# A change to a kernel

A Trainium2 kernel in raw Bass. Each change is traced through the code before it is run; then its result is given, and at the end why.

## The inputs

From the reference program:

~~~python
kernel_name = 'mk_seq_preln_d1_jaxref_r4_e22d92'
~~~

The reference program's inputs, by name, type and shape:

~~~text
L0_attn_x: float32 [4, 2048, 256]
L0_attn_mask: int32 [4, 512]
L0_attn_Wq: float32 [256, 256]
L0_attn_bq: float32 [256]
L0_attn_Wk: float32 [256, 256]
L0_attn_bk: float32 [256]
L0_attn_Wv: float32 [256, 256]
L0_attn_bv: float32 [256]
L0_attn_Wo: float32 [256, 256]
L0_attn_bo: float32 [256]
L0_ffn_router_w: float32 [8, 256]
L0_ffn_w1: float32 [8, 512, 256]
L0_ffn_b1: float32 [8, 512]
L0_ffn_w2: float32 [8, 256, 512]
L0_ffn_b2: float32 [8, 256]
~~~

## The kernel

This version passes the check below. Parts that the changes do not touch are left out, as marked.

~~~python
import math
from contextlib import ExitStack
import concourse.bass as bass
from concourse import mybir
F32, F16, BF16 = mybir.dt.float32, mybir.dt.float16, mybir.dt.bfloat16
I32, U32 = mybir.dt.int32, mybir.dt.uint32
ACT = mybir.ActivationFunctionType
ALU = mybir.AluOpType
AX = mybir.AxisListType
P = 128
B, S, D = 4, 2048, 256
H, HD = 16, 16
E, F = 8, 512
T = B * S
C = 128
STEPS = S // C
KC = D // P
VC = HD + 1
HC = H // KC
PAIRS = H // 2
STACK = 3 * 2 * HD
FC = F // P
MT = 256
# ... lines 24 to 33 left out
ROW = D + 4
TOKEN, PROB1, PROB2, FIRST = range(D, ROW)
WS = 16.0
# ... lines 37 to 40 left out
C_POW, C_LN, C_PAD = 280, 284, 285
PADS = 2 * (E + 1)
C_TOKEN, C_END = C_PAD + PADS, C_PAD + PADS + STEPS * B
# ... lines 44 to 66 left out
def build(nc, x, wqkvo, bqk, bv, bo, rw, w1, b1, w2, b2, cf, ch, cb, out):
    qk_dram = nc.dram_tensor("qk_parts", (2, 2, 4, P, B * C), F16, kind="Internal").ap()
    xg_dram = nc.dram_tensor("expert_in", (ROWS, ROW), F32, kind="Internal").ap()
    x_steps = x.rearrange("(b i p) d -> i p b d", b=B, p=C)
    out_steps = out[0:T].rearrange("(b i p) d -> i p b d", b=B, p=C)
    with ExitStack() as ctx:
        def sem(name):
            return ctx.enter_context(nc.semaphore(name))
# ... lines 75 to 79 left out
        was = sb("was", [P, 2, 4, KC, D], F16)
        cfs = sb("cfs", [P, C_END], F32)
# ... lines 82 to 86 left out
        pads = sb("pads", [P, 2, ROW], F32)
        dummy_token = sb("dummy_token", [P, 2 * E], F32)
        att = ExitStack()
        kst = sb("kst", [P, 2, PAIRS, B * C], F16, att)
        qst = sb("qst", [P, 2, PAIRS, 2, B * C], F16, att)
# ... lines 92 to 96 left out
        qkhl = sb("qkhl", [P, 2, 2 * KC, B * C], F16, att)
# ... lines 98 to 104 left out
        xs = sb("xs", [P, B, D], F32, att)
        xr = sb("xr", [P, 2, B, D], F32, att)
        st1 = sb("st1", [P, B, 6], F32, att)
        mv1 = sb("mv1", [P, B, 3], F32, att)
        ve1 = sb("ve1", [P, B], F32, att)
        rs1 = sb("rs1", [P, B], F32, att)
        sh1 = sb("sh1", [P, B], F32, att)
        st2 = sb("st2", [P, B, 6], F32, att)
# ... lines 113 to 115 left out
        xn = sb("xn", [P, B, D], F32, att)
        xT = sb("xT", [P, 2, KC, B * C], F16, att)
        et = sb("et", [P, 2, B * C], F32, att)
        lt = sb("lt", [P, 2, B * C], F32, att)
        kn = sb("kn", [P, B, D], F32, att)
        state = sb("state", [P, B, KC, HC * VC], F32, att)
# ... lines 122 to 128 left out
        lg = sb("lg", [P, B, E], F32, att)
# ... lines 130 to 169 left out
        pF = [ps("pF0"), ps("pF1")]
# ... lines 171 to 175 left out
        ident = cfs[:, C_IDENT:C_IDENT + P]
        block_mask = cbs[:, B_BLOCK:B_END]
        ident16 = cbs[:, B_IDENT:B_IDENT + P]
        mask16 = cbs[:, B_MASK:B_MASK + C].unsqueeze(1).to_broadcast([P, 4, C])
        route_bank = lambda c, b: [pR, pS[0], pS[1], pF[0]][b] if c == STEPS + 1 else pR
        route_copy = lambda c, b: xn[:, b] if c == STEPS + 1 else xn2T[:, b % 2].rearrange("p k n -> p (k n)")
        score_bank = lambda front, n: (pS + pF)[n] if not front else pS[n % 2]
        LOGITS, POS, COUNT = KC * C, KC * C + B * E, KC * C + 2 * B * E
        consts_in = sem("consts_in")
        cf_in = sem("cf_in")
        CONSTS = 16 * 7
        passed = {nc.vector.engine: sem("passed_dve"), nc.gpsimd.engine: sem("passed_pool")}
        raw_in = sem("raw_in")
        w1_in, w1_hi, w1_lo = sem("w1_in"), sem("w1_hi"), sem("w1_lo")
        wsplit_hi = sem("wsplit_hi")
        wsplit_lo = sem("wsplit_lo")
# ... lines 192 to 198 stand in the diff
        ln1_sh = sem("ln1_sh")
        ln2_st, ln2_mv, ln2_ve, ln2_rs = sem("ln2_st"), sem("ln2_mv"), sem("ln2_ve"), sem("ln2_rs")
        xn_done, xr_in, xr_done = sem("xn_done"), sem("xr_in"), sem("xr_done")
        xT_ps, xT_hi, xT_lo = sem("xT_ps"), sem("xT_hi"), sem("xT_lo")
        qk_ps, qk_neg, qk_lin, qk_f = sem("qk_ps"), sem("qk_neg"), sem("qk_lin"), sem("qk_f")
        qk_hi, qk_lo, q_out, k_out = sem("qk_hi"), sem("qk_lo"), sem("q_out"), sem("k_out")
        stack_in = [sem("stack_in0"), sem("stack_in1")]
        v_ps, v_done, v_hi, v_lo = sem("v_ps"), sem("v_done"), sem("v_hi"), sem("v_lo")
        kn_ps, kn_done = sem("kn_ps"), sem("kn_done")
# ... lines 208 to 243 left out
        which, meta, y_biased, y_done = sem("which"), sem("meta"), sem("y_biased"), sem("y_done")
# ... lines 245 to 284 left out
        def feature_rows(m, par):
            return qf[:, par, m] if m < 2 else kf[:, m - 2]
# ... lines 287 to 290 left out
        def _(sp):
            sp.dma_start(xs[:], x_steps[0]).then_inc(x_in, 16)
            sp.dma_start(cfs[:], cf).then_inc(cf_in, 16)
            sp.dma_start(bqks[:], bqk).then_inc(consts_in, 16)
            sp.dma_start(chs[:], ch).then_inc(consts_in, 16)
            sp.dma_start(bvs[:], bv.partition_broadcast(P)).then_inc(consts_in, 16)
            sp.dma_start(bos[:], bo.partition_broadcast(P)).then_inc(consts_in, 16)
            sp.dma_start(rws[:], rw.rearrange("(k p) e -> p k e", p=P)).then_inc(consts_in, 16)
            sp.dma_start(b1s[:], b1).then_inc(consts_in, 16)
            sp.dma_start(w1raw[:], w1[:, 0:F]).then_inc(w1_in, 16)
            def body(j, c, front=True, back=True):
# ... lines 302 to 310 stand in the diff
                if fr:
# ... lines 312 to 323 stand in the diff
                        elif t == 0:
                            sp.wait_ge(wsplit_lo, 4)
                            sp.wait_ge(qst_zero, 2)
                        for part in range(3):
                            if t == 1:
                                src = rows[1, part // 2].rearrange("(a r) n -> r a n", r=2 * HD)
                                sp.dma_start(kst[2 * HD * part:2 * HD * (part + 1), par], src).then_inc(stack_in[par], 16)
                                continue
                            src = rows[0, part % 2].rearrange("(a e d) n -> e d a n", e=2, d=HD)
                            for e in range(2):
                                r0 = 2 * HD * part + HD * e
                                sp.dma_start(qst[r0:r0 + HD, par, :, e], src[e]).then_inc(stack_in[par], 16)
                if fr and nx:
                    sp.wait_ge(w1_lo, i + 1)
                    sp.dma_start(w1raw[:], w1[:, bass.ds(i * F + F, F)]).then_inc(w1_in, 16)
                if c == 2:
                    sp.wait_ge(pads_set, 3)
                    for n in range(E):
                        sp.dma_start(xg_dram[DUMMY + n * MT:DUMMY + (n + 1) * MT].rearrange("(s p) d -> p s d", p=P),
                                     pads[:]).then_inc(pads_out, 16)
                        sp.dma_start(out[T + (n + 1) * MT:T + (n + 2) * MT].rearrange("(s p) d -> p s d", p=P),
                                     pads[:, :, 0:D]).then_inc(spare_out, 16)
                if c == 3:
                    sp.wait_ge(pads_out, 16 * E)
                    with nc.allow_non_contiguous_dma("one number per row"):
                        sp.dma_start(xg_dram[DUMMY:ROWS, TOKEN:TOKEN + 1].rearrange("(s p) d -> p (s d)", p=P),
                                     dummy_token[:]).then_inc(pads_out, 16)
# ... lines 351 to 359 left out
            for e in range(E):
                row = sp.value_load(tails_i[0:1, e:e + 1], min_val=0, max_val=ROWS - MT)
                sp.dma_start(xg_dram[bass.ds(row, MT)].rearrange("(s p) d -> p s d", p=P), pads[:]).then_inc(tail_out, 16)
            sp.wait_ge(tab, TAB)
            def load(j, c):
# ... lines 365 to 377 left out
                for h, row in enumerate(rows):
                    part = xg[:, c % 2, h:h + 1] if is_split(j, c) else xg[:, c % 2]
                    sp.dma_start(part, xg_dram[bass.ds(row, size), :].rearrange("(s p) d -> p s d", p=P)).then_inc(xg_in[c % 2], 16)
            tiles(sp, load, 0)
        @block.tensor
        def _(pe):
            def split3(out, lhs, rhs, n, parts=((0, 0), (0, 1), (1, 0)), low_wait=None):
                terms = [(a, b_, k) for a, b_ in parts for k in range(n)]
                for t, (a, b_, k) in enumerate(terms):
                    if low_wait and t == 2 * n:
                        pe.wait_ge(*low_wait)
                    mm = nc.tensor.matmul(out, lhs(a, k), rhs(b_, k), start=(t == 0), stop=(t == len(terms) - 1))
                return mm
            def body(j, c, front=True, back=True):
                i, _ = front_of(j, c)
                s, _ = front_of(j, c - 1)
                r, _ = front_of(j, c - 2)
                q, _ = front_of(j, c - 3)
                fr, bk, ro, sc = front and real(j, c), back and real(j, c - 1), real(j, c - 2), real(j, c - 3)
# ... lines 397 to 402 stand in the diff
                    if c >= 1:
                        pe.wait_ge(v_done, 2 * i - 1 + k)
                    for b in range(B):
                        mm = nc.tensor.transpose(pF[k][:, b * C:(b + 1) * C], xn[:, b, k * P:(k + 1) * P], ident)
                    mm.then_inc(xT_ps, 1)
                def project(m):
# ... lines 409 to 411 left out
                    if m >= 2:
                        pe.wait_ge(qk_lin, 4 * i + m - 1)
# ... lines 414 to 416 left out
                    split3(pF[m % 2][:], lambda a, k: was[:, a, w, k, k0:k0 + P], lambda a, k: xT[:, a, k], KC,
                           ((0, 0), (1, 0), (0, 1)), (xT_lo, 2 * i + 2) if m == 0 else None).then_inc(qk_ps, 1)
                def values(n):
                    pe.wait_ge(qk_lin, 4 * i + 3 + n)
                    if c == 0 and n == 0:
                        pe.wait_ge(wsplit_lo, 4)
                    for b in (2 * n, 2 * n + 1):
                        mm = split3(pF[n][:, (b % 2) * D:(b % 2 + 1) * D], lambda a, k: xT[:, a, k, b * C:(b + 1) * C],
                                    lambda a, k: was[:, a, 2, k], KC)
                    mm.then_inc(v_ps, 1)
                def k_rows(n):
                    if n == 0:
                        pe.wait_ge(qk_f, 4 * s + 4)
# ... lines 430 to 433 left out
                    for b in (2 * n, 2 * n + 1):
                        for k in range(KC):
                            c0 = (b % 2) * D + k * P
                            mm = nc.tensor.transpose(pU[:, c0:c0 + P], kf[:, k, b * C:(b + 1) * C], ident)
                    mm.then_inc(kn_ps, 1)
                def scores(b, n):
# ... lines 440 to 442 left out
                    if not fr and b == 0 and n >= 2:
                        pe.wait_ge(v_done, min(2 * (c + 1), 2 * STEPS))
# ... lines 445 to 448 left out
                    for e in range(2):
                        pr = 2 * n + e
                        mm = nc.tensor.matmul(o[:, e * 2 * C:(e + 1) * 2 * C], kst[0:STACK, sp_, pr, b * C:(b + 1) * C],
# ... lines 452 to 454 left out
                def attend(b):
# ... lines 456 to 467 left out
                    for h in range(H):
                        for a, b_ in ((0, 0), (0, 1), (1, 0)):
                            mm = nc.tensor.matmul(pO[:, h * VC:(h + 1) * VC], ahl[:, b % 2, a, h * C:(h + 1) * C],
# ... lines 471 to 476 left out
                    for k in range(KC):
                        mm = nc.tensor.matmul(pU[:, k * HC * VC:(k + 1) * HC * VC], kn[:, b, k * P:(k + 1) * P],
                                              v[:, sp_, b, k * HC:(k + 1) * HC].rearrange("p h c -> p (h c)"), start=True, stop=True)
                    mm.then_inc(u_ps, 1)
                def out_transpose(s, b):
                    g = 4 * s + b
                    pe.wait_ge(at_done, g + 1)
                    for k in range(KC):
                        mm = nc.tensor.transpose(pA[:, k * C:(k + 1) * C], at[:, k * P:(k + 1) * P], ident)
                    mm.then_inc(aT_ps, 1)
                def out_project(s, b):
# ... lines 488 to 491 left out
                    split3(pA[:, D:2 * D], lambda a, k: aT[:, a, k], lambda a, k: was[:, a, 3, k], KC).then_inc(wo_ps, 1)
                def route_transpose(b):
# ... lines 494 to 497 left out
                    for k in range(KC):
                        mm = nc.tensor.transpose(route_bank(c, b)[:, k * C:(k + 1) * C], xn2[:, c % 2, b, k * P:(k + 1) * P], ident)
                    mm.then_inc(xn2T_ps, 1)
                def route_logits(b):
                    g = 4 * r + b
                    pe.wait_ge(xn2T_done, g + 1)
                    for k in range(KC):
                        mm = nc.tensor.matmul(pR[:, LOGITS + b * E:LOGITS + (b + 1) * E],
                                              route_copy(c, b)[:, k * C:(k + 1) * C], rws[:, k],
                                              start=(k == 0), stop=(k == KC - 1))
                    mm.then_inc(lg_ps, 1)
                def route_positions():
# ... lines 510 to 514 left out
                        nc.tensor.matmul(o[:, d * E:], chs[:, H_ONES:H_ONES + P],
                                         cnt[:, 0:B - d].rearrange("p b e -> p (b e)"), start=False, stop=False,
                                         skip_group_check=True)
                    for d in range(B):
# ... lines 519 to 527 stand in the diff
                    out_transpose(r, 3)
                if bk:
                    scores(0, 1)
                if turn_k:
# ... lines 532 to 541 left out
                if fr:
# ... lines 543 to 547 left out
                if fr:
# ... lines 549 to 603 left out
                if fr:
                    values(1)
                if bk:
                    out_transpose(s, 2)
# ... lines 608 to 614 stand in the diff
                def hidden_layer():
                    p1 = (c + 1) % 2
                    experts = [pe.value_load(table[0:1, 1, bass.ds(n, 1)], min_val=0, max_val=E - 1) for n in slots(j, c + 1)]
                    width = P if is_split(j, c + 1) else MT
# ... lines 619 to 623 left out
                    for f in range(FC):
                        for h, e in enumerate(experts):
                            c0 = h * P
                            mm = split3(hidden[p1][f // 2][:, (f % 2) * MT + c0:(f % 2) * MT + c0 + width],
                                        lambda a, k: w1s[:, a, bass.ds(e * KC + k, 1), f * P:(f + 1) * P].rearrange("p e f -> p (e f)"),
                                        lambda a, k: gT[:, p1, a, k * MT + c0:k * MT + c0 + width], KC)
                        if f % 2:
                            mm.then_inc(h_ps, 1)
                def turn():
# ... lines 633 to 635 left out
                    for k in range(KC):
                        for s in range(halves(j, c + 2)):
                            mm = nc.tensor.transpose(rows_T[c % 2][:, k * MT + s * P:k * MT + (s + 1) * P],
                                                     xg[:, c % 2, s, k * P:(k + 1) * P], ident)
                    mm.then_inc(gt_ps, 1)
                def second_layer():
# ... lines 642 to 647 left out
                    for s in range(halves(j, c)):
                        e = experts[s % len(experts)]
                        mm = split3(y_bank[c % 2][:, s * D:(s + 1) * D], lambda a, f: ghl[:, c % 2, a, f, s * P:(s + 1) * P],
                                    lambda a, f: w2s[:, a, bass.ds(e, 1), f].rearrange("p e d -> p (e d)"), FC)
                    mm.then_inc(y_ps, 1)
# ... lines 653 to 665 left out
        def _(act):
            raw = kst[:].bitcast(F32).rearrange("p a b c -> p (a b c)")[:, 0:4 * KC * D]
            act.dma_start(cbs[:], cb).then_inc(consts_in, 16)
            act.dma_start(raw.rearrange("p (w n) -> p w n", w=4 * KC),
                          wqkvo.rearrange("w (k p) n -> p (w k) n", p=P)).then_inc(raw_in, 16)
            def normalise(i, half, first=False):
                if half == 0:
                    act.wait_ge(x_in, 16 * i + 16)
                    act.wait_ge(ln1_sh, i + 1)
                    if not first:
# ... lines 676 to 689 stand in the diff
                r, _ = front_of(j, c - 2)
                q, _ = front_of(j, c - 3)
                fr, bk, ro, sc = front and real(j, c), back and real(j, c - 1), real(j, c - 2), real(j, c - 3)
                turn_k, nx = front and real(j, c - 1), front and real(j, c + 1)
                par = c % 2
                def kn_rows(n):
                    act.wait_ge(kn_ps, 2 * s + 1 + n)
                    if c >= 2:
                        act.wait_ge(u_ps, 4 * s)
                    nc.scalar.activation(kn[:, 2 * n:2 * n + 2].rearrange("p b d -> p (b d)"), pU[:], ACT.Copy).then_inc(kn_done, 1)
                def score_hi(b, n):
# ... lines 701 to 704 left out
                    nc.scalar.activation(ahl[:, b % 2, 0, n * 4 * C:(n + 1) * 4 * C], score_bank(fr, n)[:], ACT.Relu).then_inc(sc_hi, 1)
                def x_hi(k):
                    act.wait_ge(xT_ps, 2 * i + k + 1)
                    if c >= 1:
                        act.wait_ge(v_ps, 2 * i)
                    nc.scalar.activation(xT[:, 0, k], pF[k][:], ACT.Copy).then_inc(xT_hi, 1)
                def feature_in(m):
                    act.wait_ge(qk_ps, 4 * i + m + 1)
                    if not (c == 0 and m < 2):
                        act.wait_ge(qk_f, 4 * i + m - 1)
                    e_, l_ = et[:, m % 2], lt[:, m % 2]
                    nc.scalar.activation(e_, pF[m % 2][:], ACT.Relu, bias=negb[:, m:m + 1], scale=-1.0 / WS).then_inc(qk_neg, 1)
                    nc.scalar.activation(l_, pF[m % 2][:], ACT.Relu, bias=linb[:, m:m + 1], scale=QS / WS).then_inc(qk_lin, 1)
                def feature_exp(m):
                    e_ = et[:, m % 2]
                    act.wait_ge(qk_neg, 8 * i + 2 * m + 1)
                    nc.scalar.activation(e_, e_, ACT.Exp, bias=cfs[:, C_LN:C_LN + 1], scale=-1.0).then_inc(qk_neg, 1)
                def feature(m):
                    feature_in(m)
                    feature_exp(m)
                def qk_high(m):
                    act.wait_ge(qk_f, 4 * i + m + 1)
# ... lines 727 to 733 stand in the diff
                    nc.scalar.activation(vhl[:, par, 0].rearrange("p b n -> p (b n)"),
                                         v[:, par].rearrange("p b h c -> p (b h c)"), ACT.Copy).then_inc(v_hi, 1)
                def row_copy(b):
# ... lines 737 to 740 left out
                    nc.scalar.activation(route_copy(c, b), route_bank(c, b)[:, 0:KC * C],
                                         ACT.Copy).then_inc(xn2T_done, 1)
                def out_hi(s, b):
# ... lines 744 to 756 stand in the diff
                    out_hi(r, 3)
                if bk:
                    score_hi(0, 1)
# ... lines 760 to 763 left out
                    nc.scalar.activation(one_exp[:, :, 1], pd[:, 0], ACT.Exp).then_inc(top_exp, 1)
                if c == STEPS + 1:
                    w2_high(0)
# ... lines 767 to 772 stand in the diff
                    score_hi(0, 2)
                if fr:
                    feature_exp(0)
# ... lines 776 to 778 left out
                if fr:
# ... lines 780 to 784 left out
                if fr:
# ... lines 786 to 789 left out
                if fr:
# ... lines 791 to 798 left out
                if c == 1 and not front:
                    w1_high()
                if fr:
                    feature(3)
                    qk_high(2)
                if bk:
# ... lines 805 to 810 stand in the diff
                    score_hi(2, 1)
                if ro:
                    row_copy(2)
# ... lines 814 to 818 left out
                if bk:
                    score_hi(2, 3)
                if bk:
# ... lines 822 to 828 stand in the diff
                    score_hi(3, 3)
# ... lines 830 to 839 stand in the diff
                                     w2raw[:, n * W2E:(n + 1) * W2E].rearrange("p e f d -> p (e f d)"), ACT.Copy,
                                     scale=WS).then_inc(w2_hi, 1)
            iterations(act, body)
            for n in range(2, W2Q):
                w2_high(n)
            def tile(j, c):
                t, _ = front_of(j, c)
                p1 = (c + 1) % 2
                def gelus():
                    experts = [act.value_load(table[0:1, 1, bass.ds(n, 1)], min_val=0, max_val=E - 1) for n in slots(j, c + 1)]
# ... lines 850 to 852 left out
                    for f in range(FC):
                        act.wait_ge(h_ps, 2 * t + 3 + f // 2)
                        for h, e in enumerate(experts):
                            c0 = (f % 2) * MT + h * P
                            nc.scalar.activation(g[:, p1, f, h * P:h * P + width], hidden[p1][f // 2][:, c0:c0 + width], ACT.Gelu,
                                                 bias=b1s[:, bass.ds(e * FC + f, 1)], scale=1.0 / WS).then_inc(gelu, 1)
                def rows_high():
# ... lines 860 to 863 left out
                    nc.scalar.activation(gT[:, c % 2, 0].rearrange("p (k n) -> p k n", k=KC)[:, :, 0:n],
                                         rows_T[c % 2][:].rearrange("p (k n) -> p k n", k=KC)[:, :, 0:n], ACT.Copy).then_inc(gt_hi, 1)
# ... lines 866 to 871 left out
                if is_tile(j, c + 1):
# ... lines 873 to 876 left out
                    nc.scalar.activation(ghl[:, p1, 0, :, 0:n], g[:, p1, :, 0:n], ACT.Copy).then_inc(g_hi, 1)
            act.wait_ge(tab, TAB)
            tiles(act, tile)
# ... lines 880 to 886 stand in the diff
            for par in range(2):
                V.memset(v[:, par].rearrange("p b h c -> p (b h) c")[:, :, HD:VC], 1.0).then_inc(ones_set, 1)
            def norm_moments(i, st, mv, ve, sems):
                dve.wait_ge(sems[0], 4 * i + 4)
                carry_wait(dve)
                for b in range(B):
                    V.bn_aggr(mv[:, b, 0:2], st[:, b]).then_inc(sems[1], 1)
                dve.wait_ge(sems[1], 4 * i + 4)
                V.tensor_reduce(ve[:], mv[:, :, 1:3], AX.X, ALU.add).then_inc(sems[2], 1)
            def stats2(s, b):
                dve.wait_ge(x1_done, 4 * s + b + 1)
                V.bn_stats(st2[:, b], x1[:, b]).then_inc(ln2_st, 1)
            def norm1_stats(i):
                dve.wait_ge(x_in, 16 * i + 16)
                for b in range(B):
                    V.bn_stats(st1[:, b], xs[:, b]).then_inc(ln1_st, 1)
            def norm1_shift(i, first=False):
                dve.wait_ge(ln1_rs, i + 1)
                if not first:
                    dve.wait_ge(xn_done, 4 * i)
                V.scalar_tensor_tensor(sh1[:], mv1[:, :, 0], -1.0, rs1[:], ALU.mult, ALU.mult).then_inc(ln1_sh, 1)
            def body(j, c, front=True, back=True):
# ... lines 909 to 912 left out
                fr, bk, ro, sc = front and real(j, c), back and real(j, c - 1), real(j, c - 2), real(j, c - 3)
                nx = front and real(j, c + 1)
                par, sp_, rp, qp = c % 2, (c - 1) % 2, c % 2, (c - 3) % 2
                def score_lo(b, n):
                    dve.wait_ge(sc_hi, 16 * s + 4 * b + n + 1)
                    cols = slice(n * 4 * C, (n + 1) * 4 * C)
                    V.scalar_tensor_tensor(ahl[:, b % 2, 1, cols], score_bank(fr, n)[:], 0.0, ahl[:, b % 2, 0, cols], ALU.max,
                                           ALU.subtract).then_inc(sc_lo, 1)
                def x_lo(k):
                    dve.wait_ge(xT_hi, 2 * i + k + 1)
                    V.tensor_tensor(xT[:, 1, k], pF[k][:], xT[:, 0, k], ALU.subtract).then_inc(xT_lo, 1)
# ... lines 924 to 963 left out
                def values(n):
                    dve.wait_ge(v_ps, 2 * i + 1 + n)
                    if c >= 2 and n == 0:
                        dve.wait_ge(u_ps, 4 * (i - 1))
                    V.scalar_tensor_tensor(v[:, par, 2 * n:2 * n + 2, :, 0:HD],
                                           pF[n][:].rearrange("p (b h c) -> p b h c", b=2, h=H), 1.0 / WS,
                                           bvs[:].rearrange("p (h c) -> p h c", h=H).unsqueeze(1).to_broadcast([P, 2, H, HD]),
                                           ALU.mult, ALU.add).then_inc(v_done, 1)
# ... lines 972 to 976 left out
                def router():
# ... lines 978 to 987 left out
                    V.scalar_tensor_tensor(pd[:, 0], mx[:, :, 1], 1.0, mx[:, :, 0], ALU.mult, ALU.subtract).then_inc(top_gap, 1)
                    link(r, ins)
                    link(r, V.tensor_reduce(ixf[:], ix[:, :, 0:2].unsqueeze(3), AX.X, ALU.add))
                    link(r, V.tensor_tensor(oh[:].rearrange("p b t e -> p (b t) e"),
                                            cfs[:, C_IOTA8:C_IOTA8 + E].unsqueeze(1).to_broadcast([P, 2 * B, E]),
                                            ixf[:].rearrange("p b t -> p (b t)").unsqueeze(2).to_broadcast([P, 2 * B, E]), ALU.is_equal))
                    V.tensor_tensor(cnt[:], oh[:, :, 0], oh[:, :, 1], ALU.add).then_inc(cnt_done, 1)
                def row_data():
                    links[0] = 5
                    V.tensor_reduce(xn2[:, qp, :, TOKEN], cfs[:, bass.ds(q * B + C_TOKEN, B)].unsqueeze(2), AX.X, ALU.add)
                    V.tensor_reduce(xn2[:, qp, :, FIRST], ixf[:, :, 0:1], AX.X, ALU.add)
                    dve.wait_ge(top_exp, q + 1)
                    link(q, V.tensor_reduce(pd[:, 1], one_exp[:], AX.X, ALU.add))
                    link(q, V.reciprocal(pd[:, 2], pd[:, 1]))
                    V.tensor_reduce(xn2[:, qp, :, PROB1], pd[:, 2].unsqueeze(2), AX.X, ALU.add)
                    V.scalar_tensor_tensor(xn2[:, qp, :, PROB2], pd[:, 2], 1.0, one_exp[:, :, 1], ALU.mult, ALU.mult)
                def router_slots():
# ... lines 1005 to 1007 left out
                    link(q, V.tensor_tensor(pos[:], pR[:, POS:POS + B * E].rearrange("p (b e) -> p b e", b=B),
                                            base[:].unsqueeze(1).to_broadcast([P, B, E]), ALU.add))
                    link(q, V.tensor_tensor(sel[:], oh[:], pos[:].unsqueeze(2).to_broadcast([P, B, 2, E]), ALU.mult))
                    if c >= 5:
                        dve.wait_ge(scat_out[qp], 128 * qh)
                    with nc.allow_low_precision("whole numbers below 2**24"):
# ... lines 1014 to 1029 stand in the diff
                    out_lo(r, 3)
                    residual(r, 2, c % 2)
                if bk:
                    score_lo(0, 1)
# ... lines 1034 to 1039 left out
                if ro and c != STEPS:
                    norm_moments(r, st2, mv2, ve2, (ln2_st, ln2_mv, ln2_ve))
# ... lines 1042 to 1091 left out
                if nx:
                    norm_moments(i + 1, st1, mv1, ve1, (ln1_st, ln1_mv, ln1_ve))
                if fr:
                    values(0)
                if bk:
                    residual(s, 1, sp_)
                if nx:
                    norm1_shift(i + 1)
# ... lines 1100 to 1105 left out
                    score_lo(3, 3)
                if fr:
                    values(1)
                if bk:
# ... lines 1110 to 1124 stand in the diff
            dve.wait_ge(cf_in, 16)
            dve.wait_ge(consts_in, CONSTS)
            V.tensor_copy(base[:], cfs[:, C_CAPS:C_CAPS + E]).then_inc(base_set, 1)
            V.tensor_scalar(negb[:], bqks[:], -1.0, None, ALU.mult).then_inc(bias_prep, 1)
            V.tensor_scalar(linb[:], bqks[:], QS, None, ALU.mult).then_inc(bias_prep, 1)
            raw = kst[:].bitcast(F32).rearrange("p a b c -> p (a b c)")[:, 0:4 * KC * D].rearrange("p (w k n) -> p w k n", w=4, k=KC)
            def attention_weight(w):
# ... lines 1132 to 1138 stand in the diff
                V.scalar_tensor_tensor(lot(w2s[:, 1, n * W2E:(n + 1) * W2E]), lot(w2raw[:, n * W2E:(n + 1) * W2E]), WS,
                                       lot(w2s[:, 0, n * W2E:(n + 1) * W2E]), ALU.mult, ALU.subtract).then_inc(w2_lo, 1)
            iterations(dve, body)
            done = [0]
            def chain(ins):
                done[0] += 1
                ins.then_inc(tab, 1)
                dve.wait_ge(tab, done[0])
            V.tensor_copy(tails_i[:], base[0:1]).then_inc(tail_done, 1)
            V.memset(upto_pair[:, 0:1], 0.0)
            chain(V.tensor_tensor(tiles_f[:, 0], base[:], cfs[:, C_CAPS:C_CAPS + E], ALU.subtract))
            chain(V.tensor_scalar(tiles_i[:, 0], tiles_f[:, 0], float(P - 1), None, ALU.add))
# ... lines 1151 to 1154 left out
            tri = cfs[:, C_TRI8:C_TRI8 + E * E].rearrange("p (a b) -> p a b", a=E)
            chain(V.tensor_tensor(upto, tiles_f[:, 2].unsqueeze(1).to_broadcast([P, E, E]), tri, ALU.mult))
            chain(V.tensor_reduce(upto_pair[:, 1:1 + E], upto, AX.X, ALU.add))
# ... lines 1158 to 1196 left out
            def tile(j, c):
                t, th = front_of(j, c)
                if is_tile(j, c + 2):
# ... lines 1200 to 1202 left out
                    V.tensor_tensor(*low_high, ALU.subtract).then_inc(gt_lo, 1)
                if is_tile(j, c + 1):
# ... lines 1205 to 1207 left out
                    V.tensor_tensor(ghl[:, p1, 1, :, 0:n], g[:, p1, :, 0:n], ghl[:, p1, 0, :, 0:n], ALU.subtract).then_inc(g_lo, 1)
                if is_tile(j, c + 2):
# ... lines 1210 to 1221 left out
                    V.tensor_copy(row_token[:, bass.ds(t + 2, 1), 0:n].rearrange("p t s -> p (t s)"), xg[:, c % 2, 0:n, TOKEN])
                    dve.wait_ge(which, which_of(j, c + 2))
                    V.tensor_tensor(row_prob[:, bass.ds(t + 2, 1), 0:n].rearrange("p t s -> p (t s)"), either[:, 0, 0:n], either[:, 1, 0:n],
                                    ALU.add).then_inc(meta, 1)
                if is_tile(j, c):
                    experts = [dve.value_load(table[0:1, 1, bass.ds(n, 1)], min_val=0, max_val=E - 1) for n in slots(j, c)]
# ... lines 1228 to 1232 left out
                    for h, e in enumerate(experts):
                        rows, n = (slice(h, h + 1), 1) if is_split(j, c) else (slice(0, 2), 2)
                        V.scalar_tensor_tensor(yt[:, c % 2, rows], y_bank[c % 2][:].rearrange("p (s d) -> p s d", s=2)[:, rows], 1.0 / WS,
                                               b2s[:, bass.ds(e, 1)].to_broadcast([P, n, D]), ALU.mult, ALU.add).then_inc(y_biased, 1)
                    dve.wait_ge(y_biased, biased_of(j, c))
                    for s in range(halves(j, c)):
                        weight = row_prob[:, bass.ds(t, 1), s:s + 1].rearrange("p t s -> p (t s)")
                        V.tensor_scalar(yt[:, c % 2, s], yt[:, c % 2, s], weight, None, ALU.mult).then_inc(y_done, 1)
            tiles(dve, tile)
# ... lines 1242 to 1251 stand in the diff
            def body(j, c, front=True, back=True):
                i, _ = front_of(j, c)
                s, _ = front_of(j, c - 1)
                r, _ = front_of(j, c - 2)
                q, qh = front_of(j, c - 3)
                fr, bk, ro, sc = front and real(j, c), back and real(j, c - 1), real(j, c - 2), real(j, c - 3)
                nx = front and real(j, c + 1)
                par, sp_, qp = c % 2, (c - 1) % 2, (c - 3) % 2
                def feature(m):
                    pool.wait_ge(qk_neg, 8 * i + 2 * m + 2)
                    pool.wait_ge(qk_lin, 4 * i + m + 1)
                    if c >= 2 and m == 0:
                        pool.wait_ge(o_ps, 4 * (i - 1))
                    if c >= 1 and m == 2:
                        pool.wait_ge(kn_ps, 2 * i)
                    G.tensor_tensor(feature_rows(m, par), et[:, m % 2], lt[:, m % 2], ALU.add).then_inc(qk_f, 1)
                def low(m):
                    pool.wait_ge(qk_hi, 4 * i + m + 1)
                    G.tensor_tensor(qkhl[:, m // 2, KC + m % KC], feature_rows(m, par), qkhl[:, m // 2, m % KC], ALU.subtract).then_inc(qk_lo, 1)
                def state_add(b):
# ... lines 1272 to 1274 left out
                    sb_ = state[:, b].rearrange("p k n -> p (k n)")
                    G.tensor_tensor(sb_, sb_, ut[:, b % 2], ALU.add).then_inc(state_new, 1)
                def scatter(b):
                    if b == 0:
                        pool.wait_ge(slot_done, q + 1)
                        carry_wait(pool)
# ... lines 1281 to 1292 stand in the diff
                    rstd(r, ve2, rs2, ln2_ve, ln2_rs)
                if fr:
                    feature(1)
# ... lines 1296 to 1304 stand in the diff
                    feature(3)
                    low(2)
                    low(3)
                if nx and c >= 2:
                    rstd(i + 1, ve1, rs1, ln1_ve, ln1_rs)
# ... lines 1310 to 1315 left out
                if fr and c >= 2:
                    add_bo(i, c)
                if sc:
                    scatter(2)
                if bk:
# ... lines 1321 to 1327 stand in the diff
                if c == 2:
# ... lines 1329 to 1337 stand in the diff
                t, _ = front_of(j, c)
                if not is_tile(j, c):
                    return
                if not is_split(j, c):
                    even, odd = [pool.value_load(settled[0:1, n, bass.ds(t - SPLIT, 1)], min_val=added_of(0, SPLIT - 2 + n),
# ... lines 1343 to 1347 left out
                elif c >= 2:
# ... lines 1349 to 1351 left out
                G.tensor_copy(to_token[:, c % 2, 0:n], row_token[:, bass.ds(t, 1), 0:n].rearrange("p t s -> p (t s)")).then_inc(token_copy, 1)
# ... lines 1353 to 1355 left out
                elif c >= 1:
# ... lines 1357 to 1360 left out
                for s in range(n):
                    if is_split(j, c) and s:
                        pool.wait_ge(added[c % 2], added_of(j, c) - 16)
                    G.indirect_dma_start(out, bass.IndirectOffsetOnAxis(ap=to_token[:, c % 2, s:s + 1], axis=0), yt[:, c % 2, s],
                                         None, compute_op=ALU.add).then_inc(added[c % 2], 16)
# ... lines 1366 to 1399 left out
~~~

## The check

Each version is built for the chip and then run in the instruction-level simulator with its race detector on. The run must end, and the outputs must be finite and agree with the reference within bounds. A version can fail by a data race, a semaphore race, a deadlock, NaN or inf, wrong values, a read of memory that it has not written, or a refusal by the build. The simulator fills memory that was never written with NaN and refuses most reads of bytes that still belong to an earlier tile.

## Change 1, to the kernel above

~~~diff
--- before.py
+++ after.py
@@ -192,7 +192,7 @@
         bias_prep = sem("bias_prep")
         ones_set = sem("ones_set")
         zero_set = sem("zero_set")
-        qst_zero = sem("qst_zero")
+        qst_zero, zero_col, pow_set = sem("qst_zero"), sem("zero_col"), sem("pow_set")
         pads_set, pads_out, spare_out = sem("pads_set"), sem("pads_out"), sem("spare_out")
         x_in = sem("x_in")
         ln1_st, ln1_mv, ln1_ve, ln1_rs = sem("ln1_st"), sem("ln1_mv"), sem("ln1_ve"), sem("ln1_rs")
@@ -302,9 +302,10 @@
                 i, _ = front_of(j, c)
                 r, _ = front_of(j, c - 2)
                 fr, ro, nx = front and real(j, c), real(j, c - 2), front and real(j, c + 1)
-                for n in range(0 if c == 1 else 2 if c == 0 else 1 if nx else 0):
-                    sp.wait_ge(xn_done, 4 * (i + n) + 4)
-                    sp.dma_start(xs[:], x_steps[bass.ds(i + n + 1, 1)].rearrange("i p b d -> p (i b) d")).then_inc(x_in, 16)
+                lead = fr and c < 2
+                if nx:
+                    sp.wait_ge(xn_done, 4 * i + 4)
+                    sp.dma_start(xs[:], x_steps[bass.ds(i + 1, 1)].rearrange("i p b d -> p (i b) d")).then_inc(x_in, 16)
                 if ro:
                     sp.wait_ge(x1_done, 4 * r + 4)
                     sp.dma_start(out_steps[bass.ds(r, 1)].rearrange("i p b d -> p (i b) d"), x1[:]).then_inc(x1_out, 16)
@@ -312,12 +313,18 @@
                     par = c % 2
                     sp.dma_start(xr[:, par], x_steps[bass.ds(i, 1)].rearrange("i p b d -> p (i b) d")).then_inc(xr_in, 16)
                     rows = qk_dram[par].rearrange("t (h k) p n -> t h (k p) n", h=2)
-                    for t, sent in enumerate((q_out, k_out)):
+                    def send(t, sent):
                         sp.wait_ge(qk_hi, 4 * i + 2 * t + 2)
                         sp.wait_ge(qk_lo, 4 * i + 2 * t + 2)
                         if c >= 2 and t == 0:
                             sp.wait_ge(stack_in[par], 144 * (j + c // 2))
                         sp.dma_start(qk_dram[par, t].rearrange("m p n -> p m n"), qkhl[:, t]).then_inc(sent, 16)
+                    if lead:
+                        send(0, q_out)
+                        send(1, k_out)
+                    for t, sent in enumerate((q_out, k_out)):
+                        if not lead:
+                            send(t, sent)
                         sp.wait_ge(sent, 16 * i + 16)
                         if t == 0 and c >= 2:
                             sp.wait_ge(sc_ps, 16 * (i - 1))
@@ -397,6 +404,15 @@
                 turn_k = front and real(j, c - 1)
                 par, sp_ = c % 2, (c - 1) % 2
                 first_s, first_r = c == 1, c == 2
+                def first_transposes():
+                    if c >= 1:
+                        pe.wait_ge(v_done, 2 * i)
+                    for b in range(B):
+                        pe.wait_ge(xn_done, 4 * i + b + 1)
+                        for k in range(KC):
+                            mm = nc.tensor.transpose(pF[k][:, b * C:(b + 1) * C], xn[:, b, k * P:(k + 1) * P], ident)
+                            if b == B - 1:
+                                mm.then_inc(xT_ps, 1)
                 def x_transposes(k):
                     if k == 0:
                         pe.wait_ge(xn_done, 4 * i + 4)
@@ -519,9 +535,13 @@
                         mm = nc.tensor.matmul(pR[:, COUNT:COUNT + E], chs[:, H_ONES:H_ONES + P], cnt[:, d], start=False,
                                               stop=(d == B - 1), skip_group_check=True)
                     mm.then_inc(pos_ps, 1)
-                if fr:
+                if fr and c < 2:
+                    first_transposes()
+                elif fr:
                     x_transposes(0)
                     x_transposes(1)
+                if c == 1 and not front:
+                    pe.wait_ge(consts_in, CONSTS)
                 if bk:
                     scores(0, 0)
                 if ro:
@@ -608,7 +628,6 @@
                     attend(3)
                     out_project(s, 2)
             pe.wait_ge(cf_in, 16)
-            pe.wait_ge(consts_in, CONSTS)
             iterations(pe, body)
             def tile(j, c):
                 t, th = front_of(j, c)
@@ -676,14 +695,16 @@
                         act.wait_ge(xT_ps, 2 * i)
                 for b in (2 * half, 2 * half + 1):
                     nc.scalar.activation(xn[:, b], xs[:, b], ACT.Identity, bias=sh1[:, b:b + 1], scale=rs1[:, b:b + 1]).then_inc(xn_done, 1)
+            def weight_high(w):
+                nc.scalar.activation(was[:, 0, w], raw.rearrange("p (w k n) -> p w k n", w=4, k=KC)[:, w], ACT.Copy,
+                                     scale=WS).then_inc(wsplit_hi, 1)
+            act.wait_ge(zero_col, 1)
+            nc.scalar.activation(qst[:, 1].bitcast(F32).rearrange("p a b c -> p (a b c)"),
+                                 st2[:, 0, 0:1].to_broadcast([P, PAIRS * B * C]), ACT.Identity).then_inc(qst_zero, 1)
             for half in range(2):
                 normalise(0, half, first=True)
             act.wait_ge(raw_in, 16)
-            for w in range(4):
-                nc.scalar.activation(was[:, 0, w], raw.rearrange("p (w k n) -> p w k n", w=4, k=KC)[:, w], ACT.Copy,
-                                     scale=WS).then_inc(wsplit_hi, 1)
-            act.wait_ge(cf_in, 16)
-            act.wait_ge(consts_in, CONSTS)
+            weight_high(0)
             def body(j, c, front=True, back=True):
                 i, _ = front_of(j, c)
                 s, _ = front_of(j, c - 1)
@@ -727,7 +748,8 @@
                     if c >= 1:
                         act.wait_ge(q_out if m < 2 else k_out, 16 * i)
                     nc.scalar.activation(qkhl[:, m // 2, m % KC], feature_rows(m, par), ACT.Copy).then_inc(qk_hi, 1)
-                def v_high():
+                def v_high(i=i):
+                    par = 0 if c == 1 and front else c % 2
                     act.wait_ge(v_done, 2 * i + 2)
                     if c >= 2:
                         act.wait_ge(o_ps, 4 * (i - 1))
@@ -744,13 +766,18 @@
                     g = 4 * s + b
                     act.wait_ge(aT_ps, g + 1)
                     nc.scalar.activation(aT[:, 0].rearrange("p k n -> p (k n)"), pA[:, 0:KC * C], ACT.Copy).then_inc(aT_hi, 1)
-                def w1_high():
+                def w1_high(i=i):
                     act.wait_ge(w1_in, 16 * i + 16)
                     nc.scalar.activation(w1s[:, 0, bass.ds(i, 1)].rearrange("p i f -> p (i f)"), w1raw[:], ACT.Copy,
                                          scale=WS).then_inc(w1_hi, 1)
                 if fr:
                     x_hi(0)
                     x_hi(1)
+                if c == 0:
+                    for w in range(1, 4):
+                        weight_high(w)
+                    act.wait_ge(cf_in, 16)
+                    act.wait_ge(consts_in, CONSTS)
                 if bk:
                     score_hi(0, 0)
                 if ro:
@@ -767,6 +794,9 @@
                     w2_high(1)
                 if fr and c >= 2:
                     w1_high()
+                if fr and c == 1:
+                    v_high(0)
+                    w1_high(0)
                 if fr:
                     feature_in(0)
                 if bk:
@@ -805,6 +835,8 @@
                     score_hi(2, 0)
                 if ro:
                     row_copy(1)
+                if c == 0:
+                    normalise(1, 0)
                 if fr:
                     qk_high(3)
                 if bk:
@@ -822,7 +854,7 @@
                     score_hi(3, 0)
                     score_hi(3, 1)
                 left = c == 1 and not front
-                if nx and c != 1 or left:
+                if nx and c >= 2 or left:
                     normalise(i + 1, 0)
                 if bk:
                     score_hi(3, 2)
@@ -830,10 +862,8 @@
                     out_hi(s, 2)
                 if nx and c != 1 or left:
                     normalise(i + 1, 1)
-                if fr and c != 1 or left:
+                if fr and c >= 2 or left:
                     v_high()
-                if c == 0:
-                    w1_high()
             def w2_high(n):
                 act.wait_ge(w2_in[n], 16)
                 nc.scalar.activation(w2s[:, 0, n * W2E:(n + 1) * W2E].rearrange("p e f d -> p (e f d)"),
@@ -880,7 +910,7 @@
         @block.vector
         def _(dve):
             V = nc.vector
-            V.memset(state[:].rearrange("p a b c -> p (a b c)"), 0.0).then_inc(zero_set, 1)
+            V.memset(st2[:, 0, 0:1], 0.0).then_inc(zero_col, 1)
             V.memset(one_exp[:, :, 0], 1.0).then_inc(ones_set, 1)
             for mv in (mv1, mv2):
                 V.memset(mv[:, :, 2], EPS).then_inc(ones_set, 1)
@@ -1014,16 +1044,50 @@
                         V.tensor_reduce(cur[:, qp], sel[:].rearrange("p b t e -> p (b t) e"), AX.X, ALU.add).then_inc(slot_done, 1)
                     link(q, V.tensor_tensor(base[:], pR[:, COUNT:COUNT + E], base[:], ALU.add))
                     assert links[0] == RT, links
-                def w1_low():
+                def w1_low(i=i):
                     dve.wait_ge(w1_hi, i + 1)
                     V.scalar_tensor_tensor(w1s[:, 1, bass.ds(i, 1)].rearrange("p i f -> p (i f)"), w1raw[:], WS,
                                            w1s[:, 0, bass.ds(i, 1)].rearrange("p i f -> p (i f)"), ALU.mult, ALU.subtract).then_inc(w1_lo, 1)
+                def feature(m):
+                    dve.wait_ge(qk_neg, 8 * i + 2 * m + 2)
+                    dve.wait_ge(qk_lin, 4 * i + m + 1)
+                    if c == 1 and m == 2:
+                        dve.wait_ge(kn_ps, 2)
+                    V.tensor_tensor(feature_rows(m, par), et[:, m % 2], lt[:, m % 2], ALU.add).then_inc(qk_f, 1)
+                def low(m):
+                    dve.wait_ge(qk_hi, 4 * i + m + 1)
+                    V.tensor_tensor(qkhl[:, m // 2, KC + m % KC], feature_rows(m, par), qkhl[:, m // 2, m % KC], ALU.subtract).then_inc(qk_lo, 1)
                 if fr:
                     x_lo(0)
                     x_lo(1)
-                if c == 0:
-                    for w in range(1, 4):
-                        attention_weight(w)
+                if fr and c < 2:
+                    if c == 0:
+                        attention_weight(1)
+                    else:
+                        w1_low(0)
+                    norm1_stats(i + 1)
+                    norm_moments(i + 1, st1, mv1, ve1, (ln1_st, ln1_mv, ln1_ve))
+                    if c == 0:
+                        attention_weight(2)
+                        attention_weight(3)
+                        V.memset(state[:].rearrange("p a b c -> p (a b c)"), 0.0).then_inc(zero_set, 1)
+                        V.memset(pads[:].rearrange("p s d -> p (s d)"), 0.0)
+                    feature(0)
+                    feature(1)
+                    low(0)
+                    norm1_shift(i + 1)
+                    feature(2)
+                    low(1)
+                    values(0)
+                    feature(3)
+                    low(2)
+                    values(1)
+                    low(3)
+                    if c == 1:
+                        V.tensor_copy(dummy_token[:], cfs[:, C_PAD + 2:C_PAD + PADS]).then_inc(pads_set, 1)
+                        for n in range(2):
+                            V.tensor_copy(pads[:, n, TOKEN:TOKEN + 1], cfs[:, C_PAD + n:C_PAD + n + 1]).then_inc(pads_set, 1)
+                    return
                 if bk:
                     score_lo(0, 0)
                 if ro:
@@ -1110,15 +1174,11 @@
                     out_lo(s, 2)
                 if ro:
                     router()
-                if c == 0 or c == 1 and not front:
+                if c == 1:
                     w1_low()
                 if bk:
                     attention(3)
                     state_part(3)
-                if c == 0:
-                    V.tensor_copy(dummy_token[:], cfs[:, C_PAD + 2:C_PAD + PADS]).then_inc(pads_set, 1)
-                    for n in range(2):
-                        V.tensor_copy(pads[:, n, TOKEN:TOKEN + 1], cfs[:, C_PAD + n:C_PAD + n + 1]).then_inc(pads_set, 1)
             norm1_stats(0)
             norm_moments(0, st1, mv1, ve1, (ln1_st, ln1_mv, ln1_ve))
             norm1_shift(0, first=True)
@@ -1132,7 +1192,6 @@
                 dve.wait_ge(wsplit_hi, w + 1)
                 V.scalar_tensor_tensor(was[:, 1, w], raw[:, w], WS, was[:, 0, w], ALU.mult, ALU.subtract).then_inc(wsplit_lo, 1)
             attention_weight(0)
-            V.memset(pads[:].rearrange("p s d -> p (s d)"), 0.0)
             def w2_low(n):
                 dve.wait_ge(w2_hi, n + 1)
                 lot = lambda x: x.rearrange("p e f d -> p (e f d)")
@@ -1242,10 +1301,9 @@
         @block.gpsimd
         def _(pool):
             G = nc.gpsimd
-            pool.wait_ge(cf_in, 16)
-            def rstd(i, ve, rs, made, done):
+            def rstd(i, ve, rs, made, done, power=cfs[:, C_POW:C_POW + B]):
                 pool.wait_ge(made, i + 1)
-                G.tensor_tensor(rs[:], ve[:], cfs[:, C_POW:C_POW + B], ALU.pow).then_inc(done, 1)
+                G.tensor_tensor(rs[:], ve[:], power, ALU.pow).then_inc(done, 1)
             def add_bo(i, c):
                 pool.wait_ge(xr_in, 16 * i + 16)
                 G.tensor_tensor(xr[:, c % 2], xr[:, c % 2], bos[:].unsqueeze(1).to_broadcast([P, B, D]), ALU.add).then_inc(xr_done, 1)
@@ -1281,12 +1339,17 @@
                     for t in range(2):
                         G.indirect_dma_start(xg_dram, bass.IndirectOffsetOnAxis(ap=cur[:, qp, 2 * b + t:2 * b + t + 1], axis=0),
                                              xn2[:, qp, b], None).then_inc(scat_out[qp], 16)
-                def v_low():
+                def v_low(i=i):
+                    par = 0 if c == 1 and front else c % 2
                     pool.wait_ge(v_hi, i + 1)
                     G.tensor_tensor(vhl[:, par, 1].rearrange("p b n -> p (b n)"), v[:, par].rearrange("p b h c -> p (b h c)"),
                                     vhl[:, par, 0].rearrange("p b n -> p (b n)"), ALU.subtract).then_inc(v_lo, 1)
-                if nx and c < 2:
+                if fr and c < 2:
+                    if c == 1:
+                        v_low(0)
+                    add_bo(i, c)
                     rstd(i + 1, ve1, rs1, ln1_ve, ln1_rs)
+                    return
                 if fr:
                     feature(0)
                 if ro:
@@ -1296,9 +1359,6 @@
                     low(0)
                     feature(2)
                     low(1)
-                if c == 1 and not front:
-                    add_bo(0, 0)
-                    add_bo(1, 1)
                 if bk:
                     state_add(0)
                 if fr:
@@ -1321,7 +1381,7 @@
                     state_add(2)
                 if sc:
                     scatter(3)
-                if fr and c != 1 or c == 1 and not front:
+                if fr or c == 1:
                     v_low()
                 if bk:
                     state_add(3)
@@ -1329,9 +1389,12 @@
                     pool.wait_ge(pads_set, 3)
                     for n in range(2):
                         G.dma_start(out[T + n * P:T + (n + 1) * P], pads[:, n, 0:D]).then_inc(added[n], ADDED0)
-            rstd(0, ve1, rs1, ln1_ve, ln1_rs)
-            for hf in range(2):
-                G.memset(qst[:, hf].bitcast(F32).rearrange("p a b c -> p (a b c)"), 0.0).then_inc(qst_zero, 1)
+            G.memset(lg[:, 0, 0:B], -0.5).then_inc(pow_set, 1)
+            pool.wait_ge(ones_set, 5)
+            G.memset(qst[:, 0].bitcast(F32).rearrange("p a b c -> p (a b c)"), 0.0).then_inc(qst_zero, 1)
+            pool.wait_ge(pow_set, 1)
+            rstd(0, ve1, rs1, ln1_ve, ln1_rs, lg[:, 0, 0:B])
+            pool.wait_ge(cf_in, 16)
             pool.wait_ge(consts_in, CONSTS)
             iterations(pool, body)
             def tile(j, c):
~~~

### Trace

1. Hunks in order.
- Semaphores `zero_col`, `pow_set` added.
- SP: one `xs` load per body; for `c < 2` both `send` calls precede the stack copies.
- PE: `first_transposes` on pF0/pF1 for c<2; the `consts_in` wait moves to the `c == 1 and not front` body.
- ACT: zeroes `qst[:, 1]` from `st2[:, 0, 0:1]`; weights 1..3 move into body 0; `v_high(0)`, `w1_high(0)` move to body 1 front; `normalise(1, 0)` moves up.
- DVE: `st2` column memset; `state` and `pads` memsets move; c<2 front gets its own list with `feature`/`low` and returns; pad copies move to c=1.
- Pool: exponent from `lg`, `qst[:, 0]` memset, short c<2 front with return, `add_bo` moved, `v_low(0)`.

2. `xs` loads. c=0: SP waits `xn_done` 4, loads x1 (`x_in` 32). c=1: waits 8, loads x2 (48). c=2: waits 12. ACT gives 8 through `normalise(1, 0)` (under `if c == 0`) and `normalise(1, 1)` (`nx and c != 1` holds), both in body 0, and 12 in the left body. DVE `norm1_stats(i + 1)` in fronts 0 and 1 waits 32 and 48. Stats of the old `xs` precede its normalisation, so the overwrite is covered.

3. Does w1 close a cycle? SP ends body 0 with `w1_lo` 1. That comes from `w1_low(0)` in DVE front 1, needing `w1_hi` 1 from ACT front 1, after `x_hi` and `v_high(0)` (`v_done` 2, from DVE front 0). None of those needs SP body 1: `xn_done` 8 needs x1, loaded in body 0. DVE asks for `x_in` 48 after `w1_low(0)`, so SP is free by then. SP ends body 1 on `w1_lo` 2, from the left body's `w1_low()` after ACT's `if c == 1 and not front: w1_high()`. The left body needs x2 and step 0's stacks, both issued already. No cycle there.

4. DVE front 0 by hand. `attention_weight(1)` needs `wsplit_hi` 2, given by ACT after its two `x_hi`. Moments 1 go out, then weights 2 and 3. `feature(0)`, `feature(1)` need `qk_neg` 2, 4; ACT's `feature_in(0)` and `(1)` skip the `qk_f` wait at c=0. `low(0)` needs `qk_hi` 1. `norm1_shift(1)` needs `ln1_rs` 2: Pool does `add_bo(0, 0)` on `xr_in` 16, then rstd on `ln1_ve` 2. `feature(2)` needs ACT's m=2, which waits `qk_f` 1. `values(0)` needs PE on `qk_lin` 3 and `wsplit_lo` 4; `feature(3)` waits on `qk_f` 2 through ACT. ACT's `normalise(1, 0)` before `qk_high(3)` needs `ln1_sh` 2, already ahead of DVE's `low(3)`. The order advances. Exact ACT placement in the left-out lines is unseen.

5. Front 1: `feature(2)` waits `kn_ps` 2. PE's `k_rows` wants `qk_f` 4, complete from body 0. `turn_k` is true in the front body, so these run there. `norm1_shift(2)` needs Pool's `v_low(0)` (on `v_hi` 1, early in ACT), `add_bo(1, 1)` (`xr_in` 32, SP start of body 1) and rstd. Nothing points back to DVE's later items.

6. Can `qk_f` or `qk_lo` counts mix between DVE and Pool? DVE makes 1..8, Pool 9 onward in body 2. Pool's left body runs `state_add`, fed by DVE's left-body state work, which follows DVE's `low(3)`. The feeding wait sits in left-out lines 1272 to 1274, though `ut` must come from there. ACT's step-2 `feature_in(0)` also waits `qk_f` 7. Mixed counts are thus separated. `kf` at step 2 is safe by the same path, plus `kn_ps` 4.

7. `qkhl` reuse: ACT `qk_high` at c=1 waits `q_out` or `k_out` 16 before writing, and DVE `low` waits that `qk_hi`. SP's lead order issues Q and K and then waits on each full count before reading `qk_dram[par]`. Correct.

8. `first_transposes`: waits `v_done` 2i, so pF0 and pF1 of the previous step are drained (ACT's feature reads were already waited by PE through `qk_lin`). Each b waits `xn_done` 4i+b+1; ACT increments in b order. At b=3, k=0 and k=1 each increment, giving 2i+1 and 2i+2; MATMULs complete in program order, as the Trainium skill's TensorE page states, so every b of bank k is in. While `x_hi(0)` reads pF0, only pF1 is still being written. `normalise(1)` waits `xT_ps` 2 before it overwrites `xn`.

9. PE without `consts_in` in fronts 0 and 1: operands are `ident` (in `cfs`, `cf_in` kept), `xn`, `xT`, `was`, `kf`. `chs`, `rws` and the cb constants serve routing, scores and attention, after the moved wait. For ACT, `negb`/`linb` are made by DVE before `x_lo`; `x_lo` gives `xT_lo` 2, which project(0) needs before `qk_ps` 1. Bytes are written first.

10. Zeroing. `qst[:, 1]` is 8·2·512 fp16 = 8192, or 4096 fp32; the source broadcasts to PAIRS·B·C = 8·512 = 4096. Shapes match. `zero_col` 1 covers the read; ACT Identity of 0 with scale 1 is 0. Pool zeroes `qst[:, 0]`. SP waits `qst_zero` 2, the full total, so neither engine's increment can stand in. DVE rewrites `st2` only in `stats2`, downstream of ACT's later work.

11. `lg[:, 0, 0:B]` is [P,4] of −0.5, guarded by `pow_set` 1; `ve1` is [P,4]. That the table at `C_POW` holds −0.5 is unseen, but the inverse square root needs it. `ones_set` reaches 1+2+2 = 5, all from DVE's preamble, so that wait returns. Later rstd calls use `cfs` after `cf_in`. `lg` is next written by routing, far downstream.

12. V halves. In front 1 `par = 0 if c == 1 and front`, i=0: `vhl[:, 0]`, `v_hi` 1, `v_lo` 1. In the left body par is 1 and i is 1, `v_done` 4. Attention of step 0 finds both. From c=2 the old placement holds. Pool's `fr or c == 1` gives one call per step.

13. Raw weights alias `kst`: 4·2·256 fp32 = 2048 = 4096 fp16, exactly `kst[:, 0]`. The stack copy waits `wsplit_lo` 4, and DVE's last split follows ACT's high part. `state` is zeroed in DVE front 0, before left-body users. `pads` is zeroed at c=0, its columns copied at c=1 by the same in-order engine, and `pads_set` 3 gates c=2.

14. rs1 reuse: Pool's rstd(2) waits `ln1_ve` 3, behind `x_in` 48, behind `xn_done` 8, so ACT has finished with `rs1`. `norm1_shift` waits `xn_done` 4 and 8 before `sh1`.

15. Weighing: no count, alias or wait cycle breaks on the printed lines. The riskiest new access is Pool's return to `kf`/`qk_f` in body 2 after DVE's use, closed by ACT's `qk_f` wait and the left body's DVE to Pool chain. Remaining doubt is in left-out orderings. The forecast is a pass.

Verdict before the run: it passes the check (chance of passing: 85 in 100).

### Result

The version passed the check.

## Why change 1 passed

A near version failed with a data race:

~~~text
RaceCondition: Single-core race (core 0)
WRITE(pads) without proper synchronization with prior op WRITE(pads) which is DVE instruction #70, but this WRITE is only synchronized with DVE instructions through #66.
Prior Instruction I-8712 : DVE Memset out=[dt.float32@pads_set:[[520, 128], [1, 520]]] mode=Const constant=0 
Current Instruction I-8714 : DVE TensorCopy out=[dt.float32@pads_set+256:[[520, 128], [1, 1]]] in=[dt.float32@cfs_set+285:[[367, 128], [1, 1]]]  update:S[pads_set]++1
~~~

From that version to this one:

~~~diff
--- before.py
+++ after.py
@@ -1072,4 +1072,5 @@
                         attention_weight(3)
                         V.memset(state[:].rearrange("p a b c -> p (a b c)"), 0.0).then_inc(zero_set, 1)
+                        V.memset(pads[:].rearrange("p s d -> p (s d)"), 0.0)
                     feature(0)
                     feature(1)
@@ -1084,5 +1085,4 @@
                     low(3)
                     if c == 1:
-                        V.memset(pads[:].rearrange("p s d -> p (s d)"), 0.0)
                         V.tensor_copy(dummy_token[:], cfs[:, C_PAD + 2:C_PAD + PADS]).then_inc(pads_set, 1)
                         for n in range(2):
~~~

The easiest place to break was the zeroing of `pads`, which carries no increment of its own. The `TOKEN` columns are later written by `V.tensor_copy(pads[:, n, TOKEN:TOKEN + 1], ...)` on the same engine, in the c == 1 list.

The near version put the memset after `low(3)`, with only the `dummy_token` copy between it and those copies. The message says the copy is synchronized with DVE only through #66, while the memset is #70. Counting back over `low(3)`, `values(1)` and `low(2)`, #66 is likely `feature(3)`, which ACT's `qk_high(3)` waits on before `low(3)` may run. Nothing after the memset came back to DVE through a semaphore.

Here the memset stands in the c == 0 list before `feature(0)`. That feature increments `qk_f`; ACT's `qk_high(0)` waits `qk_f` 1 and increments `qk_hi`; DVE's `low(0)` waits `qk_hi` 1. A later DVE instruction is thus confirmed complete long before the copies of c == 1, and the earlier memset with it.

The deciding rule comes from the message: program order on DVE does not order two writes for the checker; a wait or an explicit drain must cover the first. The Trainium skill's VectorE page says that DVE's DRAIN does not make a same-engine read-after-write safe. It does not state the write-after-write case, and the near version on a chip is not run.

The trace in hindsight. The forecast was right, but the `pads` risk was closed by a wrong cause. Step 13 is false where it takes queue order as the guard: "its columns copied at c=1 by the same in-order engine". The near version had that same order and raced. What orders them is the round trip `qk_f` 1, `qk_hi` 1 in step 0. Step 4 had listed `low(0)`'s wait on `qk_hi` 1 without tying it to the memset. Step 15 named Pool's return to `kf` as riskiest and passed over `pads`.

The count work of steps 2 to 12 and 14 holds on recount. Step 4 left ACT's placement open and step 6 rested on left-out `state_add` waits; step 11 assumed the table holds −0.5. The pass settles those doubts for the simulator's run.

To carry over. When an initialising write without an increment is moved near a later write of the same bytes on the same engine, find a compute instruction of that engine at or after it whose semaphore returns to that engine before the second write, or put an explicit drain between them; queue order alone did not satisfy the checker here.
